# A change to a kernel

A Trainium2 kernel in raw Bass. Each change is traced through the code before it is run; then its result is given, and at the end why.

## The inputs

The reference program's inputs, by name, type and shape:

~~~text
x: float32 [1250, 512]
src: int32 [20000]
dst: int32 [20000]
L0_gnn_adj_norm_sp: float32 [1]
L0_gnn_W: float32 [512, 512]
L0_gnn_b: float32 [512]
L0_gnn_gamma: float32 [512]
L0_gnn_beta: float32 [512]
L0_ffn_router_w: float32 [512, 16]
L0_ffn_router_b: float32 [16]
L0_ffn_w1: float32 [16, 512, 256]
L0_ffn_b1: float32 [16, 256]
L0_ffn_w2: float32 [16, 256, 512]
L0_ffn_b2: float32 [16, 512]
L1_gnn_W_qkv: float32 [1536, 512]
L1_gnn_b_qkv: float32 [1536]
L1_gnn_W_ff: float32 [512, 512]
L1_gnn_b_ff: float32 [512]
L1_ffn_ln_scale: float32 [512]
L1_ffn_ln_bias: float32 [512]
L1_ffn_shared_in_w: float32 [2048, 512]
L1_ffn_shared_out_w: float32 [512, 1024]
L1_ffn_shared_out_b: float32 [512]
L1_ffn_expert_in_w: float32 [2048, 512]
L1_ffn_expert_out_weight: float32 [8, 512, 1024]
L1_ffn_expert_out_bias: float32 [8, 512]
L1_ffn_group_gate_w: float32 [2, 512]
L1_ffn_expert_gate_w: float32 [8, 512]
L1_ffn_group_bias: float32 [2]
L1_ffn_expert_bias: float32 [8]
~~~

## The kernel

This version passes the check below. Parts that the changes do not touch are left out, as marked.

~~~python
import numpy as np
import concourse.bass as bass
from concourse import mybir
from contextlib import ExitStack
F32 = mybir.dt.float32
F32R = mybir.dt.float32r
BF16 = mybir.dt.bfloat16
F16 = mybir.dt.float16
U16 = mybir.dt.uint16
I32 = mybir.dt.int32
ALU = mybir.AluOpType
ACT = mybir.ActivationFunctionType
AX = mybir.AxisListType
N = 1250
D = 512
E = 20000
TP = 125
NT = N // TP
ET = E // TP
DC = D // 128
SPANS = [(0, 500), (500, 500), (1000, 250)]
GROUPS = [(0, 4), (4, 4), (8, 2)]
EPS = 1e-5
WHOLE = 1.5 * 2.0 ** 23
FAR = 1.0e30
# ... lines 26 to 31 stand in the diff
TOP2 = 2
class OnChip:
    pass
def shared_memory(nc, *tiles):
    with ExitStack() as here:
        return [here.enter_context(nc.sbuf_tensor(n, s, t)) for n, s, t in tiles]
# ... lines 38 to 43 left out
def adjacency_stage(nc, k, d):
    ctx = ExitStack()
    sb = lambda n, s, t: ctx.enter_context(nc.sbuf_tensor(n, s, t))
    pb = lambda n, s, t: ctx.enter_context(nc.psum_tensor(n, s, t))
    sem = lambda n: nc.alloc_semaphore(name=n)
    HALF = ET // 2
    with ctx:
# ... lines 51 to 64 left out
        before = sb("before", [NT, NT], F32)
# ... lines 66 to 72 left out
        nodes_i = k.XT[0:TP, 2, :].bitcast(I32)
        counts = [k.XT[0:TP, p, :] for p in range(2)]
        pA = [pb(f"pA{p}", [128, 1536], F32) for p in range(2)]
        pT = [pb(f"pT{p}", [128, 512], F32) for p in range(2)]
# ... lines 77 to 98 left out
        with nc.Block() as block:
            @block.sync
            def _(sp):
# ... lines 102 to 107 left out
                sp.dma_start(k.RB[:, :], d["router_b"].rearrange("(a n) -> a n", a=1).to_broadcast([TP, R1])).then_inc(k.router_in, 16)
# ... lines 109 to 129 left out
            def _(dve):
# ... lines 131 to 140 left out
                nc.vector.tensor_scalar(tile_down[:, :], tile_up[:, :], -1.0, float(ET + 1), ALU.mult, ALU.add).then_inc(step, 1)
                nc.vector.tensor_scalar(first[:, 1:2], first[:, 0:1], float(TP - 1), None, ALU.add).then_inc(step, 1)
# ... lines 143 to 162 left out
                nc.vector.tensor_scalar(reach[:, 2:3], reach[:, 0:1], -1.0, float(ET), ALU.mult, ALU.add).then_inc(step, 1)
                dve.wait_ge(step, 13)
                nc.vector.tensor_scalar(reach[:, 2:3], reach[:, 2:3], float(ET - 1), None, ALU.min).then_inc(step, 1)
# ... lines 166 to 172 left out
                nc.vector.tensor_scalar(reach[:, 3:4], reach[:, 3:4], WHOLE, float(RING), ALU.subtract, ALU.mult).then_inc(reach_done, 1)
# ... lines 174 to 176 left out
                nc.vector.tensor_scalar(reach[:, 6:7], pT[0][0:NT, 510:511], float(ET), None, ALU.add).then_inc(step, 1)
# ... lines 178 to 299 left out
def normalise_rows_scalar(nc, k, act, s):
    act.wait_ge(s.moments, NT)
    nc.scalar.activation(k.STD[:, :], k.MV[:, :, 1], ACT.Sqrt, bias=k.EPSC[0:TP, 0:1]).then_inc(s.std, 1)
# ... lines 303 to 306 left out
class NextNorm:
    def __init__(self, sem, name, banks):
        self.banks = banks
        self.stats, self.moments, self.std, self.rstd = sem(name + "_stats"), sem(name + "_moments"), sem(name + "_std"), sem(name + "_rstd")
        self.rows, self.turned, self.taken = sem(name + "_rows"), sem(name + "_turned"), sem(name + "_taken")
    def vector(self, nc, k, dve, t):
        if t < NT:
            nc.vector.bn_stats(k.STATS[:, t, :], k.X[:, t, :]).then_inc(self.stats, 1)
            dve.wait_ge(self.stats, t + 1)
            nc.vector.bn_aggr(k.MV[:, t, :], k.STATS[:, t, :]).then_inc(self.moments, 1)
        if t > 0:
            dve.wait_ge(self.std, t)
            nc.vector.reciprocal(k.RSTD[:, t - 1:t], k.STD[:, t - 1:t]).then_inc(self.rstd, 1)
            dve.wait_ge(self.rstd, t)
            nc.vector.tensor_scalar(k.XN[:, t - 1, :], k.X[:, t - 1, :], k.MV[:, t - 1, 0:1], k.RSTD[:, t - 1:t],
                                    ALU.subtract, ALU.mult).then_inc(self.rows, 1)
    def scalar(self, nc, k, act, between=None):
        for t in range(NT + 2):
            if between and t:
                between(t - 1)
            if t < NT:
                act.wait_ge(self.moments, t + 1)
                nc.scalar.activation(k.STD[:, t:t + 1], k.MV[:, t, 1:2], ACT.Sqrt, bias=k.EPSC[0:TP, 0:1]).then_inc(self.std, 1)
            if t >= 2:
                act.wait_ge(self.turned, t - 1)
                nc.scalar.activation(k.XT[:, :, (t - 2) * TP:(t - 1) * TP],
                                     self.banks[(t - 2) % len(self.banks)][:, 0:DC * TP].rearrange("p (c n) -> p c n", n=TP),
                                     ACT.Copy).then_inc(self.taken, 1)
    def tensor(self, nc, k, pe, behind=None, ahead=None):
        for t in range(NT + 1):
            if ahead:
                ahead(t)
            if t < NT:
                pe.wait_ge(self.rows, t + 1)
                if t >= len(self.banks):
                    pe.wait_ge(self.taken, t - len(self.banks) + 1)
                for c in range(DC):
                    last = nc.tensor.transpose(self.banks[t % len(self.banks)][:, c * TP:(c + 1) * TP],
                                               k.XN[:, t, c * 128:(c + 1) * 128], k.IDENT[0:TP, 0:TP])
                last.then_inc(self.turned, 1)
            if behind and t:
                behind(t - 1)
def graph_stage(nc, k, d):
    ctx = ExitStack()
    pb = lambda n, s, t: ctx.enter_context(nc.psum_tensor(n, s, t))
    sem = lambda n: nc.alloc_semaphore(name=n)
    with ctx:
        bank = [pb(f"gbank{i}", [128, 512], F32) for i in range(6)]
# ... lines 355 to 368 left out
        squared, std_done, gain, scaled, back_mm, added = sem("squared"), sem("std_done"), sem("gain"), sem("scaled"), sem("back_mm"), sem("added")
        nextnorm = NextNorm(sem, "m", bank[0:4])
        rows_stored, blank, blanked = sem("rows_stored"), sem("blank"), sem("blanked")
        BLANK = ctx.enter_context(nc.sbuf_tensor("BLANK", [128, D], F32))
        with nc.Block() as block:
            @block.sync
            def _(sp):
                sp.wait_ge(blank, 1)
                sp.dma_start(k.rows_out[0:halves_max(R1, TOP1) * HALF_ROWS, :].rearrange("(h p) c -> p h c", p=128),
                             BLANK[:, :].unsqueeze(1).to_broadcast([128, halves_max(R1, TOP1), D])).then_inc(blanked, 16)
                for part in (k.f_rows_in[:, 0:D], k.f_rows_in[:, D:H2], k.f_rows_out):
                    sp.dma_start(part.rearrange("(h p) c -> p h c", p=128),
                                 BLANK[:, :].unsqueeze(1).to_broadcast([128, part.shape[0] // 128, D])).then_inc(blanked, 16)
                for t in range(NT):
                    sp.wait_ge(nextnorm.rows, t + 1)
# ... lines 384 to 387 left out
            def _(dve):
# ... lines 389 to 423 left out
                nc.vector.tensor_tensor(k.LG[:, :, :], bank[5][0:TP, 0:NT * R1].rearrange("p (t e) -> p t e", e=R1),
                                        k.RB[:, :].unsqueeze(1).to_broadcast([TP, NT, R1]), ALU.add).then_inc(added, 1)
            @block.scalar
            def _(act):
# ... lines 428 to 439 left out
                for n in range(3 * DC):
                    f, (c0, w) = n // 3, SPANS[n % 3]
                    act.wait_ge(z_mm, n + 1)
                    nc.scalar.activation(k.ZT[:, f, c0:c0 + w], bank[n % 6][:, 0:w], ACT.Identity, bias=SHIFT[:, f:f + 1]).then_inc(z_taken, 1)
# ... lines 444 to 449 left out
                nc.scalar.activation(VAR[:, :], VAR[:, :], ACT.Sqrt, bias=k.EPSC[:, 0:1], scale=1.0 / N).then_inc(std_done, 1)
                act.wait_ge(gain, 2)
                act.wait_ge(z_taken, 3 * DC)
                def scale(i, f):
                    c0, w = SPANS[i]
                    nc.scalar.activation(k.ZT[:, f, c0:c0 + w], k.ZT[:, f, c0:c0 + w], ACT.Identity, bias=k.COLS[:, 2, f:f + 1],
                                         scale=GAIN[:, f:f + 1]).then_inc(scaled, 1)
# ... lines 457 to 467 left out
            def _(pe):
# ... lines 469 to 496 left out
                def turn_back(t):
                    for i in range(t * TP // 500, (t * TP + TP - 1) // 500 + 1):
                        pe.wait_ge(scaled, DC * (i + 1))
# ... lines 500 to 504 left out
                def route(t):
                    pe.wait_ge(nextnorm.taken, t + 1)
# ... lines 507 to 527 left out
class Sorted:
    def __init__(self, nc, k, ctx, name, experts, top):
        sb = lambda n, s, t: ctx.enter_context(nc.sbuf_tensor(name + n, s, t))
        sem = lambda n: nc.alloc_semaphore(name=name + n)
# ... lines 532 to 564 left out
    def tensor(self, nc, pe, k, places, totals):
        R = self.R
        pe.wait_ge(self.lower_done, 8)
        pe.wait_ge(self.selected, 1)
        flat = self.SEL16[:, :, :].rearrange("p t e -> p (t e)")
        for t in range(NT):
            last = nc.tensor.matmul(totals[:, 0:R], self.ONE[:, :], self.SEL16[:, t, :], start=t == 0, stop=t == NT - 1)
        last.then_inc(self.counted, 1)
        nc.tensor.matmul(places[0:TP, 0:NT * R], self.EARLIER[:, :], flat, start=True, stop=False)
        for s in range(1, NT):
            last = nc.tensor.matmul(places[0:TP, s * R:NT * R], self.ONE[:, 0:TP], flat[:, 0:(NT - s) * R], start=False, stop=s == NT - 1)
        last.then_inc(self.counted, 1)
    def vector(self, nc, dve, places, totals):
# ... lines 578 to 602 left out
        chain(nc.vector.scalar_tensor_tensor(out=self.SLOT[:, :, :], in0=self.TAB[0:TP, 1, :].unsqueeze(1).to_broadcast([TP, NT, R]),
                                             scalar=float(HALF_ROWS), in1=places[0:TP, 0:NT * R].rearrange("p (t e) -> p t e", e=R),
# ... lines 605 to 607 left out
        slot = self.SLOT[:, :, :].rearrange("p t e -> p (t e)").unsqueeze(1).to_broadcast([TP, K, NT * R])
# ... lines 609 to 612 left out
    def weigh(self, nc, dve, weighed, before):
# ... lines 614 to 616 left out
        gate = self.GATE[:, :, :].rearrange("p t e -> p (t e)").unsqueeze(1).to_broadcast([TP, K, NT * R])
# ... lines 618 to 628 left out
def mixture_stage(nc, k, d):
    ctx = ExitStack()
    sb = lambda n, s, t: ctx.enter_context(nc.sbuf_tensor(n, s, t))
    pb = lambda n, s, t: ctx.enter_context(nc.psum_tensor(n, s, t))
    sem = lambda n: nc.alloc_semaphore(name=n)
    HC = H1 // 128
# ... lines 635 to 642 left out
    with ctx:
# ... lines 644 to 646 left out
        BIAS = sb("BIAS", [128, HC, HM], F32)
# ... lines 648 to 669 left out
        TURN_I = sb("TURN_I", [1, 2], I32)
        THEN = sb("THEN", [128, LAST], I32)
        LG = k.LG
        GT = sb("GT", [R1, N], F32)
        COL = sb("COL", [TP, 3, NT], F32)
# ... lines 675 to 681 stand in the diff
        settled, numbered, passed = sem("m_settled"), sem("m_numbered"), sem("m_passed")
        hot, numbered_hot, who_mm, who_ready = sem("hot"), sem("numbered_hot"), sem("who_mm"), sem("who_ready")
        b1_in, tail_in = sem("b1_in"), sem("tail_in")
        row_in, gathered, chosen = [sem(f"row_in{i}") for i in range(RING)], sem("gathered"), sem("chosen")
# ... lines 686 to 694 left out
        with nc.Block() as block:
# ... lines 696 to 723 left out
            @block.gpsimd
            def _(pool):
                pool.memset(WHO[:, :], 0).then_inc(numbered, 1)
# ... lines 727 to 732 stand in the diff
                pool.wait_ge(settled, TURN_AT + 5)
                turn = last_turn(pool)
                pool.wait_ge(who_ready, 1)
# ... lines 736 to 741 left out
                pool.tensor_copy(THEN[:, :], WHO[:, bass.ds(turn, LAST)]).then_inc(chosen, 1)
# ... lines 743 to 747 left out
                with pool.Fori(RING, turn, RING) as n:
# ... lines 749 to 758 left out
                pool.wait_ge(row_in[RING - 1], 4 * turn)
# ... lines 760 to 773 left out
            def _(dve):
# ... lines 775 to 778 left out
                for e in range(R1):
                    if e:
                        nc.vector.tensor_tensor(BEAT[:, :, e, 0:e], LG[:, :, 0:e], LG[:, :, e:e + 1].to_broadcast([TP, NT, e]),
                                                ALU.is_ge).then_inc(settled, 1)
                    nc.vector.tensor_tensor(BEAT[:, :, e, e:R1], LG[:, :, e:R1], LG[:, :, e:e + 1].to_broadcast([TP, NT, R1 - e]),
# ... lines 784 to 791 left out
                nc.vector.tensor_tensor(LG[:, :, :], LG[:, :, :], COL[:, 0, :].unsqueeze(2).to_broadcast([TP, NT, R1]),
# ... lines 793 to 814 left out
                nc.vector.tensor_tensor(HOTA, COUNT[0:TP, 0:HM].unsqueeze(1).to_broadcast([TP, TOP1 * NT, HM]),
                                        PLACE[:, 0, :].unsqueeze(2).to_broadcast([TP, TOP1 * NT, HM]), ALU.is_equal).then_inc(hot, 1)
# ... lines 817 to 825 left out
                nc.vector.tensor_scalar(TURN[:, :], TURN[:, :], WHOLE, float(RING), ALU.subtract, ALU.mult).then_inc(settled, 1)
# ... lines 827 to 832 left out
                nc.vector.tensor_tensor(BEGUN[:, :, 0:R1], COUNT[:, 0:HM].unsqueeze(2).to_broadcast([128, HM, R1]),
                                        D1.TAB[:, 1, :].unsqueeze(1).to_broadcast([128, HM, R1]), ALU.is_ge).then_inc(settled, 1)
# ... lines 835 to 839 left out
                for h in range(HC):
                    nc.vector.tensor_tensor(OWNED, OWNER, B1[:, h, :].unsqueeze(1).to_broadcast([128, HM, R1]), ALU.mult).then_inc(settled, 1)
# ... lines 842 to 865 left out
            def _(act):
# ... lines 867 to 885 left out
                turn, ahead = last_turn(act), last_turn(act, 2)
# ... lines 887 to 892 left out
                def half(g, rows, which):
                    for h in range(HC):
                        act.wait_ge(hid_mm, HC * g + h + 1)
                        nc.scalar.activation(HID[:, h, :], hbank[h][:, 0:HALF_ROWS], ACT.Relu,
                                             bias=BIAS[:, h, bass.ds(g, 1)]).then_inc(hid_done, 1)
# ... lines 898 to 908 left out
                with act.Fori(0, ahead) as g:
                    half(g, SLOTS, bass.ds((g + 2) % RING, 1))
                with act.Fori(ahead, total) as g:
                    half(g, TAIL, bass.ds((g - ahead) % LAST, 1))
                nextnorm.scalar(nc, k, act)
            @block.tensor
            def _(pe):
# ... lines 916 to 922 left out
                def add_bias(t):
                    if 3 <= t < 7:
                        pe.wait_ge(bias_kept, t - 2)
                    bank = (hbank + ybank[0:1])[t % 3] if t < 7 else ybank[t - 6]
                    nc.tensor.matmul(bank[0:TP, :], GT[:, t * TP:(t + 1) * TP], k.B2[:, :], start=True, stop=True).then_inc(bias_mm, 1)
# ... lines 928 to 945 left out
                with pe.Fori(0, R1 // 2) as u:
                    for p in range(2):
                        halves, base = D1.halves(pe, 2 * u + p), D1.base(pe, 2 * u + p)
                        with pe.Fori(base, base + halves) as g:
# ... lines 950 to 956 left out
                            turn_slots(g + 1)
                            pe.wait_ge(y_copied, g + 1)
                            for h in range(HC):
# ... lines 960 to 967 stand in the diff
def attention_stage(nc, k, d):
    ctx = ExitStack()
    sb = lambda n, s, t: ctx.enter_context(nc.sbuf_tensor(n, s, t))
# ... lines 971 to 977 stand in the diff
    MASK, TURN, MULTIPLY, MESSAGE, OUT = 1, 3, 5, 6, 7
    PLACE = NT + 2
    LAST = HEADS * PLACE - 1 + OUT
    PREPARED = [LAST - 8, LAST - 7, LAST - 5, LAST - 3]
    def unit(s, stage):
# ... lines 983 to 991 stand in the diff
        V = sb("V", [TP, NT, 128], F32)
        VS = sb("VS", [TP, NT, 2, 2 * DK], F32R)
        PROB = [sb(f"PROB{p}", [TP, N], F32) for p in range(3)]
# ... lines 995 to 997 left out
        WFF = sb("WFF", [128, D], F32)
        WFFH = [sb(f"WFFH{p}", [128, D], F32R) for p in range(2)]
        WFFL = [sb(f"WFFL{p}", [128, D], F32R) for p in range(2)]
        OUTS = [sb(f"OUTS{p}", [TP, D], F32) for p in range(2)]
        TOP = sb("TOP", [TP, UNITS], F32)
        DEN = sb("DEN", [TP, UNITS], F32)
        score = pb("score", [128, 1536], F32)
# ... lines 1005 to 1015 stand in the diff
        den_step = sem("den_step")
        ff_mm, ff_scaled = sem("ff_mm"), sem("ff_scaled")
# ... lines 1018 to 1023 stand in the diff
            return turn[0:TP, 512 * b0:512 * (b0 + nb)].rearrange("p (b c) -> p b c", b=nb)[:, :, 0:w * TP].rearrange("p b (t n) -> p b t n", n=TP)
        def pt_tiles(part, u, t0, n):
            nb = (n + 3) // 4
            return pt(part, u, t0, n).rearrange("p (b t) n -> p b t n", b=nb)
        with nc.Block() as block:
            @block.sync
            def _(sp):
# ... lines 1031 to 1039 stand in the diff
                        j = g // 2 + 1
                        sp.wait_ge(v_mm, 3 * j)
                        sp.dma_start(k.WV[:, :, :], d["v_w"].rearrange("(c p) f -> p c f", p=128)[:, :, 128 * j:128 * (j + 1)]).then_inc(k.wv_in, 16)
                    if g + 2 < HEADS:
                        sp.wait_ge(proj_mm, 3 * g + 3)
                        sp.dma_start(k.WQK[g % 2][:, :, :], d["qk_w"][g + 2].rearrange("(c p) f -> p c f", p=128)).then_inc(k.wqk_in[g % 2], 16)
                    if g + 1 < HEADS:
                        sp.wait_ge(wff_low, g + 1)
                        load_ff(g + 1)
                sp.wait_ge(proj_mm, 3 * HEADS)
                for j, row in enumerate((d["ln_scale"], d["ln_bias"])):
                    sp.dma_start(k.LNROWS[:, j, :], row.rearrange("(a n) -> a n", a=1).to_broadcast([TP, D])).then_inc(k.scale_in, 16)
                sp.wait_ge(v_mm, 3 * HEADS // 2)
                sp.dma_start(k.GW[:, :, :], d["gate_w"].rearrange("(c p) e -> p c e", p=128)).then_inc(k.gate_in, 16)
                sp.dma_start(k.GB[:, :], d["gate_b"].rearrange("(a n) -> a n", a=1).to_broadcast([TP, G2 + R2])).then_inc(k.gate_in, 16)
                for h in range(2):
                    if h:
                        sp.wait_ge(masked, UNITS - NT + 3)
                    for q in range(2):
                        c0 = H2 * q + 512 * h
                        sp.dma_start(k.WEX[:, h, q, :, :], d["in_w"][1, :, c0:c0 + 512].rearrange("(c p) f -> p c f", p=128)).then_inc(k.wex_in[h], 16)
# ... lines 1061 to 1080 stand in the diff
                    else:
                        for t in range(NT):
                            add_out(NT * (g - 1) + t)
                for p in range(2):
# ... lines 1085 to 1092 stand in the diff
                        if j and i == 0:
                            dve.wait_ge(v_low, j)
                        nc.vector.tensor_tensor(V[:, t0:t0 + n, :], score[0:TP, 512 * i:512 * i + 128 * n].rearrange("p (t c) -> p t c", c=128),
                                                BV[:, 128 * j:128 * (j + 1)].unsqueeze(1).to_broadcast([TP, n, 128]), ALU.add).then_inc(v_biased, 1)
                def qk_rest(g, spans):
# ... lines 1098 to 1106 stand in the diff
                    if u >= 3:
                        dve.wait_ge(turned, 2 * (u - 3) + 2)
                    nc.vector.tensor_tensor_reduce(out=five(PROB[u % 3][:, :]), in0=blocks5(score[0:TP, 0:1280]), in1=five(k.NM[:, u % NT, :]),
                                                   scale=1.0, scalar=0.01 * FAR, op0=ALU.add, op1=ALU.min,
                                                   accum_out=TOP[:, u:u + 1]).then_inc(masked, 1)
# ... lines 1112 to 1116 left out
                def message_rest(p):
# ... lines 1118 to 1120 left out
                    nc.vector.tensor_tensor(MTL[p % 2][:, :], message[:, 0:2 * TP], MTH[p % 2][:, :], ALU.subtract).then_inc(msg_low, 1)
# ... lines 1122 to 1133 left out
                def v_rest(j):
                    dve.wait_ge(v_high, 2 * j + 2)
                    if j:
                        dve.wait_ge(msg_mm, NT * j)
                    for h in range(2):
                        last = nc.vector.tensor_tensor(VS[:, :, h, DOWN], V[:, :, DK * h:DK * (h + 1)], VS[:, :, h, UP], ALU.subtract)
                    last.then_inc(v_low, 1)
                def finish(u):
# ... lines 1142 to 1145 left out
                    nc.vector.scalar_tensor_tensor(out=k.X[:, t, :], in0=ff[0:TP, :], scalar=DEN[:, u:u + 1], in1=k.X[:, t, :],
# ... lines 1147 to 1155 left out
                for s in range(LAST + 1):
# ... lines 1157 to 1172 left out
                    if g < HEADS:
# ... lines 1174 to 1176 left out
                            qk_rest(g, SHARES[t])
                        if t == 3:
                            ff_rest(g)
                        if t == 4 and g % 2 == 0:
# ... lines 1181 to 1195 stand in the diff
                    nc.scalar.activation(PROB[u % 3][:, :], PROB[u % 3][:, :], ACT.Exp, bias=TOP[:, u:u + 1], scale=-1.0,
                                         accum_out=DEN[:, u:u + 1]).then_inc(exped, 1)
                def scale_out(u):
# ... lines 1199 to 1202 left out
                    nc.scalar.activation(OUTS[u % 2][:, :], ff[0:TP, :], ACT.Copy, scale=DEN[:, u:u + 1]).then_inc(ff_scaled, 1)
                def message_first(p):
# ... lines 1205 to 1207 left out
                    nc.scalar.activation(MTH[p % 2][:, :], message[:, 0:2 * TP], ACT.Copy).then_inc(msg_high, 1)
# ... lines 1209 to 1219 left out
                def v_first(j):
                    act.wait_ge(v_biased, 3 * j + 3)
                    if j:
                        act.wait_ge(msg_mm, NT * j)
                    for h in range(2):
                        nc.scalar.activation(VS[:, :, h, UP], V[:, :, DK * h:DK * (h + 1)], ACT.Copy).then_inc(v_high, 1)
                def expert_high(i):
                    act.wait_ge(k.wex_in[i // 2], 32)
                    act.wait_ge(masked, UNITS - 4 if i < 2 else UNITS)
                    nc.scalar.activation(k.WEXHIGH[:, i // 2, i % 2, :, :], k.WEX[:, i // 2, i % 2, :, :], ACT.Copy).then_inc(k.wex_high, 1)
                for s in range(LAST + 1):
# ... lines 1231 to 1241 left out
                    if g < HEADS:
# ... lines 1243 to 1250 left out
                act.wait_ge(k.moments, NT // 2)
                nc.scalar.activation(k.STD[:, 0:NT // 2], k.MV[:, 0:NT // 2, 1], ACT.Sqrt, bias=k.EPSQ[0:TP, 0:1], scale=1.0 + EPS).then_inc(k.std, 1)
            @block.tensor
# ... lines 1254 to 1261 stand in the diff
                            for c in range(DC):
                                last = nc.tensor.matmul(score[0:TP, col:col + 128], k.XT[:, c, (t0 + t) * TP:(t0 + t + 1) * TP],
# ... lines 1264 to 1272 stand in the diff
                            pe.wait_ge(v_biased, 3 * (g // 2) + i + 1)
                        for c in range(DC):
                            last = nc.tensor.matmul(score[:, 512 * i:512 * i + w], k.WQK[g % 2][:, c, :], k.XT[:, c, c0:c0 + w],
                                                    start=c == 0, stop=c == DC - 1)
                        last.then_inc(proj_mm, 1)
                def scores(u):
                    g, t = divmod(u, NT)
# ... lines 1280 to 1285 stand in the diff
                        col = c0 * 256 // 250
                        for part, K in enumerate((KHIGH, KLOW)):
                            last = nc.tensor.matmul(blocks5(score[0:TP, col:col + w * 256 // 250]), Q[:, t * TP:(t + 1) * TP],
                                                    five(K[:, c0:c0 + w]), start=part == 0, stop=part == 1)
                    last.then_inc(score_mm, 1)
                def out(u):
# ... lines 1292 to 1297 left out
                    for part, (M, W) in enumerate(((MTH, WFFH), (MTL, WFFH), (MTH, WFFL))):
                        last = nc.tensor.matmul(ff[0:TP, :], M[p % 2][:, mine], W[g % 2][:, :], start=part == 0, stop=part == 2)
                    last.then_inc(ff_mm, 1)
                def multiply(p, second):
                    h = p // (NT // 2) % 2
                    if not second:
                        pe.wait_ge(prob_low, 4 * p + 4)
                        pe.wait_ge(v_low, p // NT + 1)
                        if p:
                            pe.wait_ge(msg_low, p)
                    for q in range(5 * second, 5 * second + 5):
                        for part, P in enumerate((k.PTH, PTL)):
                            last = nc.tensor.matmul(message[:, 0:2 * TP], VS[:, q, h, :], P[p % 2][:, q, :],
# ... lines 1311 to 1321 left out
                for s in range(LAST + 1):
# ... lines 1323 to 1325 left out
                    if unit(s, OUT) is not None:
                        out(unit(s, OUT))
                    for late in range(2):
# ... lines 1329 to 1335 stand in the diff
                            project_qk(g, SHARES[t])
                    if unit(s, 0) is not None:
                        scores(unit(s, 0))
def feedforward_stage(nc, k, d):
    ctx = ExitStack()
    sb = lambda n, s, t: ctx.enter_context(nc.sbuf_tensor(n, s, t))
    pb = lambda n, s, t: ctx.enter_context(nc.psum_tensor(n, s, t))
    sem = lambda n: nc.alloc_semaphore(name=n)
    HC = H2 // 128
# ... lines 1345 to 1353 left out
    with ctx:
        SKIP = NT * D - DC * N
        XT, _, MID, WIN0, WIN1 = shared_memory(
# ... lines 1357 to 1364 left out
        _, HIDLATE, WSHARED, _, RES = shared_memory(
# ... lines 1366 to 1374 left out
        HID = lambda j, c0, w: HIDFIRST[:, j, c0:c0 + w] if j < 2 else HIDLATE[:, j - 2, c0:c0 + w]
# ... lines 1376 to 1386 left out
        D2 = Sorted(nc, k, ctx, "f_", R2, TOP2)
        bank = [pb(f"fbank{i}", [128, 512], F32) for i in range(6)]
        Y = pb("fy", [128, 2, 512], F32)
        gate_bank = Y[:, 1, :]
        turned_bank = [Y[:, 0, :], bank[4][:, :], Y[:, 0, :], bank[5][:, :], Y[:, 0, :], bank[0][:, :], bank[1][:, :], Y[:, 0, :], bank[2][:, :], bank[3][:, :]]
        rstd, centred, rows_done = sem("f_rstd"), sem("f_centred"), sem("f_rows_done")
        turned, taken = sem("f_turned"), sem("f_taken")
        bias_in, lower_done = sem("f_bias_in"), sem("f_lower")
# ... lines 1395 to 1410 left out
        half = lambda h: slice(HC // 2 * h, HC // 2 * (h + 1))
# ... lines 1412 to 1415 left out
        with nc.Block() as block:
            @block.sync
            def _(sp):
# ... lines 1419 to 1421 left out
                sp.dma_start(EB[0:R2, :], d["expert_out_b"]).then_inc(bias_in, 16)
                sp.dma_start(EB[R2:R2 + 1, :], d["shared_out_b"].rearrange("(a n) -> a n", a=1)).then_inc(bias_in, 16)
# ... lines 1424 to 1457 left out
            def _(pool):
# ... lines 1459 to 1463 left out
                for h in range(2):
                    pool.dma_start(WRAW[:, half(h), :], woutv[1][:, half(h), :]).then_inc(raw_in[h], 16)
# ... lines 1466 to 1473 left out
                for h in range(2):
                    pool.wait_ge(w_low, h + 1)
                    pool.dma_start(WRAW[:, half(h), :], woutv[2][:, half(h), :]).then_inc(raw_in[h], 16)
                for e in range(1, R2):
# ... lines 1478 to 1482 left out
                    for h in range(2):
                        pool.wait_ge(raw_in[h], 16 * (e + 1))
                        pool.tensor_copy(WHIGH[e % 2][:, half(h), :], WRAW[:, half(h), :]).then_inc(w_high, 1)
# ... lines 1486 to 1489 left out
                        if e + 1 < R2:
                            pool.dma_start(WRAW[:, half(h), :], woutv[e + 2][:, half(h), :]).then_inc(raw_in[h], 16)
# ... lines 1492 to 1506 left out
            def _(dve):
# ... lines 1508 to 1615 left out
                def weights_low(e):
                    for h in range(2):
                        dve.wait_ge(w_high, 2 * e + h + 1)
                        nc.vector.tensor_tensor(WLOW[e % 2][:, half(h), :], WRAW[:, half(h), :], WHIGH[e % 2][:, half(h), :], ALU.subtract).then_inc(w_low, 1)
                def shared_rows(j):
                    for i, (c0, w) in enumerate(SPANS):
# ... lines 1622 to 1625 left out
                        nc.vector.tensor_tensor(HID(j, c0, w), SILU[m % 2][:, 0:w], bank[2 * b + 1][:, 0:w], ALU.mult).then_inc(hid_done, 1)
# ... lines 1627 to 1634 left out
                def slots_low_part(g, q):
                    dve.wait_ge(slots_high[q], g + 1)
                    nc.vector.tensor_tensor(SLOW[:, half(q), :], bank[q][:, :].rearrange("p (c n) -> p c n", n=128),
                                            SHIGH[:, half(q), :], ALU.subtract).then_inc(slots_low[q], 1)
# ... lines 1639 to 1661 left out
                for t in range(NT):
                    dve.wait_ge(shared_mm, t + 1)
                    nc.vector.tensor_tensor(k.X[:, t, :], k.X[:, t, :], bank[2 + t % 4][0:TP, :], ALU.add).then_inc(shared_added, 1)
            @block.scalar
            def _(act):
                def keep_rows(t):
                    act.wait_ge(turned, t + 1)
                    turned_rows = turned_bank[t][:, 0:DC * TP].rearrange("p (c n) -> p c n", n=TP)
                    nc.scalar.activation(XT[:, :, t * TP:(t + 1) * TP], turned_rows, ACT.Copy).then_inc(taken, 1)
                    nc.scalar.activation(XHIGH[:, :, t * TP:(t + 1) * TP], turned_rows, ACT.Copy).then_inc(x_high, 1)
                rest = slice(NT // 2, NT)
                nc.scalar.activation(k.STD[:, rest], k.MV[:, rest, 1], ACT.Sqrt, bias=k.EPSQ[0:TP, 0:1], scale=1.0 + EPS).then_inc(k.std, 1)
# ... lines 1674 to 1678 left out
                for m in range(ER):
# ... lines 1680 to 1685 left out
                    nc.scalar.activation(SILU[m % 2][0:TP, :], bank[2 * (m % 3)][0:TP, :], ACT.Silu).then_inc(ex_silu, 1)
# ... lines 1687 to 1692 left out
                def weights_high(e):
                    for h in range(2):
                        act.wait_ge(raw_in[h], 16 * (e + 1))
                        nc.scalar.activation(WHIGH[e % 2][:, half(h), :], WRAW[:, half(h), :], ACT.Copy).then_inc(w_high, 1)
                def shared_rows(j):
                    for i, (c0, w) in enumerate(SPANS):
# ... lines 1699 to 1705 left out
                        nc.scalar.activation(SILU[m % 2][:, 0:w], bank[2 * b][:, 0:w], ACT.Silu).then_inc(silu_done, 1)
# ... lines 1707 to 1710 left out
                def slots_high_part(g, q):
                    act.wait_ge(slots_turned[q], g + 1)
                    nc.scalar.activation(SHIGH[:, half(q), :], bank[q][:, :].rearrange("p (c n) -> p c n", n=128), ACT.Copy).then_inc(slots_high[q], 1)
# ... lines 1714 to 1733 left out
                for g, (t0, n) in enumerate(GROUPS):
                    act.wait_ge(cnt_turned, g + 1)
                    nc.scalar.activation(CT[0:R2, t0 * TP:(t0 + n) * TP], (bank[0:2] + [Y[:, 0, :]])[g][0:R2, 0:n * TP], ACT.Copy).then_inc(cnt_copied, 1)
            @block.tensor
            def _(pe):
                LATER = {2: 1, 4: 3, 7: 5}
                def turn(t):
# ... lines 1741 to 1765 left out
                def gate(t):
                    pe.wait_ge(taken, t + 1)
# ... lines 1768 to 1785 left out
                def shared_rows(j):
                    pe.wait_ge(win_high, j + 1)
                    pe.wait_ge(win_low, j + 1)
                    for i, (c0, w) in enumerate(SPANS):
# ... lines 1790 to 1795 left out
                        for s in range(2):
                            for part, (W, T) in enumerate(((WINHIGH, XHIGH), (WINHIGH, XLOW), (WINLOW, XHIGH))):
                                for c in range(DC):
                                    last = nc.tensor.matmul(bank[2 * b + s][:, 0:w], W[j % 2][:, s, c, :], T[:, c, c0:c0 + w],
# ... lines 1800 to 1805 left out
                def turn_slots(g, q):
                    pe.wait_ge(slots_in[q], 16 * g + 16)
                    for c in range(HC // 2):
                        last = nc.tensor.transpose(bank[q][:, c * 128:(c + 1) * 128], SLOTS[:, q, c * 128:(c + 1) * 128], k.IDENT[:, :])
# ... lines 1810 to 1829 left out
                pe.wait_ge(bias_in, 32)
                pe.wait_ge(shared_in, 16)
                pe.wait_ge(hid_done, 3 * HC)
                for g, (t0, n) in enumerate(GROUPS):
                    for t in range(n):
                        last = nc.tensor.transpose((bank[0:2] + [Y[:, 0, :]])[g][0:R2, t * TP:(t + 1) * TP], D2.SEL[:, t0 + t, :], k.IDENT[0:TP, 0:TP])
                    last.then_inc(cnt_turned, 1)
                for t in range(NT):
                    if t >= 4:
                        pe.wait_ge(shared_added, t - 3)
                    for j in range(HC):
                        nc.tensor.matmul(bank[2 + t % 4][0:TP, :], HID(j, t * TP, TP), WSHARED[:, j, :], start=j == 0, stop=False)
                    if t == 0:
                        pe.wait_ge(cnt_copied, 3)
                    nc.tensor.matmul(bank[2 + t % 4][0:TP, :], CT[:, t * TP:(t + 1) * TP], EB[:, :], start=False, stop=True).then_inc(shared_mm, 1)
# ... lines 1845 to 1847 left out
def program(nc, d):
    with ExitStack() as ctx:
        sb = lambda n, s, t: ctx.enter_context(nc.sbuf_tensor(n, s, t))
# ... lines 1851 to 1857 left out
        k.rows = nc.dram_tensor("m_rows", (N, D), F32, kind="Internal").ap()
# ... lines 1859 to 1862 left out
        k.STD = sb("STD", [TP, NT], F32)
        k.RSTD = sb("RSTD", [TP, NT], F32)
        k.wqk_in = [ctx.enter_context(nc.semaphore(f"wqk_in{p}")) for p in range(2)]
# ... lines 1866 to 1871 stand in the diff
        with ExitStack() as graph:
            with ExitStack() as rows:
                k.XN = rows.enter_context(nc.sbuf_tensor("XN", [TP, NT, D], F32))
            k.PTH = [graph.enter_context(nc.sbuf_tensor(f"PTH{p}", [TP, NT, 2 * TP], F32R)) for p in range(2)]
            graph.enter_context(nc.sbuf_tensor("rows_end", [TP, NT * D - 4 * NT * TP], F32))
            k.XT = graph.enter_context(nc.sbuf_tensor("XT", [128, DC, N], F32))
            k.NM = graph.enter_context(nc.sbuf_tensor("NM", [TP, NT, N], F32))
            k.RW = graph.enter_context(nc.sbuf_tensor("RW", [128, DC, R1], F32))
            k.RB = graph.enter_context(nc.sbuf_tensor("RB", [TP, R1], F32))
            k.LG = graph.enter_context(nc.sbuf_tensor("LG", [TP, NT, R1], F32))
            k.B2 = graph.enter_context(nc.sbuf_tensor("B2", [R1, D], F32))
            with ExitStack() as gnn:
                k.ZT, = shared_memory(nc, ("ZT", [128, DC, N], F32))
                k.AT = gnn.enter_context(nc.sbuf_tensor("AT", [TP, NT, N], F32))
                k.WT = gnn.enter_context(nc.sbuf_tensor("WT", [128, DC, D], F32))
                k.COLS = gnn.enter_context(nc.sbuf_tensor("COLS", [128, 3, DC], F32))
# ... lines 1888 to 1890 left out
                graph_stage(nc, k, d)
                nc.clear_and_free_semaphores(nc.allocated_since(before))
                nc.all_engine_barrier()
# ... lines 1894 to 1899 stand in the diff
            for first, last in runs(used):
                nc.gpsimd.sem_clear(range(first, last + 1))
            attention_stage(nc, k, d)
            nc.extend_free_semaphores(used)
        feedforward_stage(nc, k, d)
def layout(nc, inputs):
    arrays = {
        "x": inputs["x"], "src": inputs["src"], "dst": inputs["dst"],
        "gnn_w": inputs["L0_gnn_W"].T,
        "gnn_cols": np.stack([inputs["L0_gnn_b"], inputs["L0_gnn_gamma"], inputs["L0_gnn_beta"]]).reshape(3, DC, 128).transpose(2, 0, 1),
# ... lines 1910 to 1913 left out
    wqkv = inputs["L1_gnn_W_qkv"].reshape(3, HEADS, DK, D)
    bqkv = inputs["L1_gnn_b_qkv"].reshape(3, HEADS, DK)
    arrays |= {
        "qk_w": wqkv[0:2].transpose(1, 3, 0, 2).reshape(HEADS, D, 2 * DK), "v_w": wqkv[2].reshape(D, D).T,
        "qk_b": bqkv[0:2].transpose(0, 2, 1).reshape(2 * DK, HEADS), "v_b": bqkv[2].reshape(D),
        "ff_w": inputs["L1_gnn_W_ff"].T, "ff_b": inputs["L1_gnn_b_ff"],
    }
    rows = lambda w: w.T[None]
    arrays |= {
        "in_w": np.concatenate([rows(inputs["L1_ffn_shared_in_w"]), rows(inputs["L1_ffn_expert_in_w"])]),
        "out_w": np.concatenate([rows(inputs["L1_ffn_shared_out_w"]), inputs["L1_ffn_expert_out_weight"].transpose(0, 2, 1)]),
        "gate_w": np.concatenate([inputs["L1_ffn_group_gate_w"], inputs["L1_ffn_expert_gate_w"]]).T,
        "gate_b": np.concatenate([inputs["L1_ffn_group_bias"], inputs["L1_ffn_expert_bias"]]),
# ... lines 1927 to 1930 left out
    for name, a in arrays.items():
        arrays[name] = a = np.ascontiguousarray(a)
# ... lines 1933 to 1944 left out
~~~

## The check

Each version is built for the chip and then run in the instruction-level simulator with its race detector on. The run must end, and the outputs must be finite and agree with the reference within bounds. A version can fail by a data race, a semaphore race, a deadlock, NaN or inf, wrong values, a read of memory that it has not written, or a refusal by the build. The simulator fills memory that was never written with NaN and refuses most reads of bytes that still belong to an earlier tile.

## Change 1, to the kernel above

~~~diff
--- before.py
+++ after.py
@@ -26,6 +26,7 @@
 R1, H1 = 16, 256
 TOP1 = 4
 HEADS, DK = 8, 64
+SCALE = 1.0 / float(np.sqrt(DK))
 H2 = 1024
 G2, EG2 = 2, 4
 R2 = G2 * EG2
@@ -675,7 +676,7 @@
         D1 = Sorted(nc, k, ctx, "m_", R1, TOP1)
         bank = [pb(f"mbank{i}", [128, 512], F32) for i in range(8)]
         ybank, tbank, hbank = bank[0:4], bank[4:6], bank[6:8]
-        nextnorm = NextNorm(sem, "a", bank[0:4])
+        nextnorm = NextNorm(sem, "a", bank[3:5])
         w_ready = [sem(f"w_ready{p}") for p in range(2)]
         vstep, shifted, exped = sem("m_vstep"), sem("shifted"), sem("exped")
         gates_turned, gates_copied, bias_mm, bias_kept, bias_added = sem("gates_turned"), sem("gates_copied"), sem("bias_mm"), sem("bias_kept"), sem("bias_added")
@@ -727,6 +728,10 @@
                 pool.iota(COUNT_I[:, :], pattern=[[1, HALF_ROWS]], base=0, channel_multiplier=0).then_inc(numbered, 1)
                 pool.iota(TOKEN_I[:, :], pattern=[[TP, NT]], base=0, channel_multiplier=1).then_inc(numbered, 1)
                 D1.gpsimd(nc, pool)
+                pool.wait_ge(k.bias_in, 48)
+                pool.tensor_scalar(k.BQK[0:DK, :], k.BQK[0:DK, :], -SCALE, None, ALU.mult).then_inc(k.scaled, 1)
+                pool.wait_ge(k.wqk_in[0], 16)
+                pool.tensor_scalar(k.WQK[0][:, :, 0:DK], k.WQK[0][:, :, 0:DK], -SCALE, None, ALU.mult).then_inc(k.scaled, 1)
                 pool.wait_ge(D1.table_done, 1)
                 total = D1.total(pool)
                 stored = [D1.base(pool, R1 - TOP1 + r + 1) for r in range(TOP1 - 1)] + [total]
@@ -960,8 +965,26 @@
                                 pe.wait_ge(hid_done, HC * g + h + 1)
                                 last = nc.tensor.matmul(ybank[0][:, :], HID[:, h, :], W2[p][:, h, :], start=h == 0, stop=h == HC - 1)
                             last.then_inc(y_mm, 1)
-                nextnorm.tensor(nc, k, pe)
+                def project_first(t):
+                    pe.wait_ge(nextnorm.taken, t + 1)
+                    if t == 0:
+                        pe.wait_ge(k.wv_in, 16)
+                        pe.wait_ge(k.scaled, 2)
+                    i = t // 4
+                    for c in range(DC):
+                        last = nc.tensor.matmul(bank[i][0:TP, 128 * (t % 4):128 * (t % 4 + 1)], k.XT[:, c, t * TP:(t + 1) * TP], k.WV[:, c, :],
+                                                start=c == 0, stop=c == DC - 1)
+                    if t in (3, 7, 9):
+                        last.then_inc(k.v_mm, 1)
+                        c0, w = SPANS[i]
+                        for c in range(DC):
+                            last = nc.tensor.matmul(bank[5 + i][:, 0:w], k.WQK[0][:, c, :], k.XT[:, c, c0:c0 + w], start=c == 0, stop=c == DC - 1)
+                        last.then_inc(k.proj_mm, 1)
+                nextnorm.tensor(nc, k, pe, project_first)
 def load_projections(sp, k, d):
+    sp.dma_start(k.BQK[:, :], d["qk_b"]).then_inc(k.bias_in, 16)
+    sp.dma_start(k.BV[:, :], d["v_b"].rearrange("(a n) -> a n", a=1).to_broadcast([TP, D])).then_inc(k.bias_in, 16)
+    sp.dma_start(k.BFF[:, :], d["ff_b"].rearrange("(a n) -> a n", a=1).to_broadcast([TP, D])).then_inc(k.bias_in, 16)
     for g in range(2):
         sp.dma_start(k.WQK[g][:, :, :], d["qk_w"][g].rearrange("(c p) f -> p c f", p=128)).then_inc(k.wqk_in[g], 16)
     sp.dma_start(k.WV[:, :, :], d["v_w"].rearrange("(c p) f -> p c f", p=128)[:, :, 0:128]).then_inc(k.wv_in, 16)
@@ -971,7 +994,6 @@
     pb = lambda n, s, t: ctx.enter_context(nc.psum_tensor(n, s, t))
     sem = lambda n: nc.alloc_semaphore(name="t_" + n)
     UNITS = HEADS * NT
-    SCALE = 1.0 / float(np.sqrt(DK))
     UP, DOWN = slice(0, DK), slice(DK, 2 * DK)
     HALVES = [(0, 8), (8, 2)]
     SHARES = [(0,), (1, 2)]
@@ -983,9 +1005,7 @@
         g, t = divmod(s - stage, PLACE)
         return NT * g + t - 2 if 0 <= g < HEADS and t >= 2 else None
     with ctx:
-        BQK = sb("BQK", [128, HEADS], F32)
-        BV = sb("BV", [TP, D], F32)
-        BFF = sb("BFF", [TP, D], F32)
+        BQK, BV, BFF = k.BQK, k.BV, k.BFF
         Q = sb("Q", [128, N], F32R)
         KHIGH = sb("KHIGH", [128, N], F32R)
         KLOW = sb("KLOW", [128, N], F32R)
@@ -1005,11 +1025,12 @@
         turn = pb("turn", [128, 1536], F32)
         message = pb("message", [128, 512], F32)
         ff = pb("ff", [128, D], F32)
-        bias_in, zeroed_scaled = sem("bias_in"), sem("zeroed_scaled")
+        zeroed_scaled = sem("zeroed_scaled")
         bff_added = sem("bff_added")
         wff_in, wff_high, wff_low = sem("wff_in"), sem("wff_high"), sem("wff_low")
-        v_mm, v_biased, v_high, v_low = sem("v_mm"), sem("v_biased"), sem("v_high"), sem("v_low")
-        proj_mm, qk_high, qk_low = sem("proj_mm"), sem("qk_high"), sem("qk_low")
+        v_mm, proj_mm = k.v_mm, k.proj_mm
+        v_biased, v_high, v_low = sem("v_biased"), sem("v_high"), sem("v_low")
+        qk_high, qk_low = sem("qk_high"), sem("qk_low")
         score_mm, masked, exped = sem("score_mm"), sem("masked"), sem("exped")
         turned, prob_high, prob_low = sem("turned"), sem("prob_high"), sem("prob_low")
         msg_mm, msg_high, msg_low = sem("msg_mm"), sem("msg_high"), sem("msg_low")
@@ -1018,6 +1039,9 @@
         out_added = [sem(f"out_added{p}") for p in range(2)]
         pt = lambda part, u, t0, n: part[u // 2 % 2][:, t0:t0 + n, TP * (u % 2):TP * (u % 2 + 1)]
         turn_tile = lambda t: turn[0:TP, 512 * (t // 4) + TP * (t % 4):512 * (t // 4) + TP * (t % 4 + 1)]
+        def projected(g, i, half, w):
+            bank = (turn[:, 1024:1536], message, ff)[i] if g == 0 else score[:, 512 * i:512 * (i + 1)]
+            return bank[half, 0:w]
         def turn_tiles(t0, n):
             b0, nb = t0 // 4, (n + 3) // 4
             w = min(n, 4)
@@ -1031,9 +1055,6 @@
                 def load_ff(g):
                     for half in (UP, DOWN):
                         sp.dma_start(WFF[half, :], d["ff_w"][DK * g:DK * (g + 1), :]).then_inc(wff_in, 16)
-                sp.dma_start(BQK[:, :], d["qk_b"]).then_inc(bias_in, 16)
-                sp.dma_start(BV[:, :], d["v_b"].rearrange("(a n) -> a n", a=1).to_broadcast([TP, D])).then_inc(bias_in, 16)
-                sp.dma_start(BFF[:, :], d["ff_b"].rearrange("(a n) -> a n", a=1).to_broadcast([TP, D])).then_inc(bias_in, 16)
                 load_ff(0)
                 for g in range(HEADS):
                     if g % 2 == 0 and g + 2 < HEADS:
@@ -1061,20 +1082,18 @@
             @block.gpsimd
             def _(pool):
                 pool.memset(KLOW[DOWN, :].bitcast(F32), 0.0).then_inc(zeroed_scaled, 1)
-                pool.wait_ge(bias_in, 48)
-                pool.wait_ge(zeroed_scaled, 1)
-                pool.tensor_scalar(BQK[UP, :], BQK[UP, :], -SCALE, None, ALU.mult).then_inc(zeroed_scaled, 1)
                 def add_out(u):
                     pool.wait_ge(ff_scaled, u + 1)
                     if u >= NT:
                         pool.wait_ge(out_added[u % 2], 16 * ((u - NT) // 2 + 1))
                     pool.dma_start(k.X[:, u % NT, :], OUTS[u % 2][:, :], accum_op=ALU.add).then_inc(out_added[u % 2], 16)
                 for g in range(HEADS):
-                    pool.wait_ge(k.wqk_in[g % 2], 16 * (g // 2 + 1))
-                    pool.wait_ge(zeroed_scaled, g + 2)
-                    if g == 1:
-                        pool.wait_ge(bff_added, NT)
-                    pool.tensor_scalar(k.WQK[g % 2][:, :, UP], k.WQK[g % 2][:, :, UP], -SCALE, None, ALU.mult).then_inc(zeroed_scaled, 1)
+                    if g:
+                        pool.wait_ge(k.wqk_in[g % 2], 16 * (g // 2 + 1))
+                        pool.wait_ge(zeroed_scaled, g)
+                        if g == 1:
+                            pool.wait_ge(bff_added, NT)
+                        pool.tensor_scalar(k.WQK[g % 2][:, :, UP], k.WQK[g % 2][:, :, UP], -SCALE, None, ALU.mult).then_inc(zeroed_scaled, 1)
                     if g == 0:
                         for t in range(NT):
                             pool.tensor_tensor(k.X[:, t, :], k.X[:, t, :], BFF[:, :], ALU.add).then_inc(bff_added, 1)
@@ -1085,8 +1104,8 @@
                     pool.wait_ge(out_added[p], 16 * len(range(p, UNITS - NT, 2)))
             @block.vector
             def _(dve):
-                dve.wait_ge(bias_in, 48)
-                dve.wait_ge(zeroed_scaled, 2)
+                dve.wait_ge(k.bias_in, 48)
+                dve.wait_ge(k.scaled, 2)
                 def v_bias(j):
                     for i, (t0, n) in enumerate(GROUPS):
                         dve.wait_ge(v_mm, 3 * j + i + 1)
@@ -1098,9 +1117,9 @@
                     for i in spans:
                         c0, w = SPANS[i]
                         dve.wait_ge(qk_high, 9 * g + 3 * i + 3)
-                        nc.vector.scalar_tensor_tensor(out=Q[DOWN, c0:c0 + w], in0=score[UP, 512 * i:512 * i + w], scalar=BQK[UP, g:g + 1],
+                        nc.vector.scalar_tensor_tensor(out=Q[DOWN, c0:c0 + w], in0=projected(g, i, UP, w), scalar=BQK[UP, g:g + 1],
                                                        in1=Q[UP, c0:c0 + w], op0=ALU.add, op1=ALU.subtract).then_inc(qk_low, 1)
-                        nc.vector.scalar_tensor_tensor(out=KLOW[UP, c0:c0 + w], in0=score[DOWN, 512 * i:512 * i + w], scalar=BQK[DOWN, g:g + 1],
+                        nc.vector.scalar_tensor_tensor(out=KLOW[UP, c0:c0 + w], in0=projected(g, i, DOWN, w), scalar=BQK[DOWN, g:g + 1],
                                                        in1=KHIGH[DOWN, c0:c0 + w], op0=ALU.add, op1=ALU.subtract).then_inc(qk_low, 1)
                 def mask(u):
                     dve.wait_ge(score_mm, u + 1)
@@ -1181,15 +1200,15 @@
                             v_rest(g // 2)
             @block.scalar
             def _(act):
-                act.wait_ge(bias_in, 48)
-                act.wait_ge(zeroed_scaled, 2)
+                act.wait_ge(k.bias_in, 48)
+                act.wait_ge(k.scaled, 2)
                 def qk_first(g, spans):
                     for i in spans:
                         c0, w = SPANS[i]
                         act.wait_ge(proj_mm, 3 * g + i + 1)
-                        nc.scalar.activation(Q[UP, c0:c0 + w], score[UP, 512 * i:512 * i + w], ACT.Identity, bias=BQK[UP, g:g + 1]).then_inc(qk_high, 1)
+                        nc.scalar.activation(Q[UP, c0:c0 + w], projected(g, i, UP, w), ACT.Identity, bias=BQK[UP, g:g + 1]).then_inc(qk_high, 1)
                         for half in (DOWN, UP):
-                            nc.scalar.activation(KHIGH[half, c0:c0 + w], score[DOWN, 512 * i:512 * i + w], ACT.Identity,
+                            nc.scalar.activation(KHIGH[half, c0:c0 + w], projected(g, i, DOWN, w), ACT.Identity,
                                                  bias=BQK[DOWN, g:g + 1]).then_inc(qk_high, 1)
                 def exponent(u):
                     act.wait_ge(masked, u + 1)
@@ -1254,8 +1273,7 @@
             def _(pe):
                 def project_v(j):
                     pe.wait_ge(k.wv_in, 16 * (j + 1))
-                    if j:
-                        pe.wait_ge(masked, 2 * NT * j)
+                    pe.wait_ge(masked, 2 * NT * j)
                     for t0, n in GROUPS:
                         for t in range(n):
                             col = 128 * (t0 + t)
@@ -1264,9 +1282,8 @@
                                                         k.WV[:, c, :], start=c == 0, stop=c == DC - 1)
                         last.then_inc(v_mm, 1)
                 def project_qk(g, spans):
-                    pe.wait_ge(zeroed_scaled, g + 3)
-                    if g:
-                        pe.wait_ge(masked, NT * g)
+                    pe.wait_ge(zeroed_scaled, g + 1)
+                    pe.wait_ge(masked, NT * g)
                     for i in spans:
                         c0, w = SPANS[i]
                         if g % 2 == 0:
@@ -1280,6 +1297,9 @@
                     if t == 0:
                         pe.wait_ge(qk_high, 9 * g + 9)
                         pe.wait_ge(qk_low, 6 * g + 6)
+                        if g == 0:
+                            pe.wait_ge(zeroed_scaled, 1)
+                            pe.wait_ge(v_biased, 3)
                     else:
                         pe.wait_ge(masked, u)
                     for c0, w in SPANS:
@@ -1329,7 +1349,7 @@
                         u = unit(s, MULTIPLY + late)
                         if u is not None and u % 2 == 0:
                             multiply(u // 2, late)
-                    if g < HEADS:
+                    if 0 < g < HEADS:
                         if t == 0 and g % 2 == 0:
                             project_v(g // 2)
                         if t < 2:
@@ -1866,6 +1886,7 @@
         k.wv_in = ctx.enter_context(nc.semaphore("wv_in"))
         k.wex_in = [ctx.enter_context(nc.semaphore(f"wex_in{h}")) for h in range(H2 // 512)]
         k.wex_high, k.wex_low, k.scale_in, k.gate_in = (ctx.enter_context(nc.semaphore(n)) for n in ("wex_high", "wex_low", "f_scale_in", "f_gate_in"))
+        k.bias_in, k.scaled, k.v_mm, k.proj_mm = (ctx.enter_context(nc.semaphore(n)) for n in ("t_bias_in", "t_scaled", "t_v_mm", "t_proj_mm"))
         k.stats, k.moments, k.std = (ctx.enter_context(nc.semaphore(n)) for n in ("f_stats", "f_moments", "f_std"))
         k.WEX, k.WEXHIGH = shared_memory(nc, gap("before_wex", NT * D), ("WEX", [128, H2 // 512, 2, DC, 512], F32), ("WEXHIGH", [128, H2 // 512, 2, DC, 512], F32R))[1:]
         k.WEXLOW = shared_memory(nc, gap("before_low", NT * D), ("WEXLOW", [128, H2 // 512, 2, DC, 512], F32R))[1]
@@ -1894,6 +1915,9 @@
             k.LNROWS, k.GW, k.GB = shared_memory(nc, ("LNROWS", [TP, 2, D], F32), ("GW", [128, DC, G2 + R2], F32), ("GB", [TP, G2 + R2], F32))
             k.WQK = [graph.enter_context(nc.sbuf_tensor(f"WQK{p}", [128, DC, 128], F32)) for p in range(2)]
             k.WV = graph.enter_context(nc.sbuf_tensor("WV", [128, DC, 128], F32))
+            k.BQK = graph.enter_context(nc.sbuf_tensor("BQK", [128, HEADS], F32))
+            k.BV = graph.enter_context(nc.sbuf_tensor("BV", [TP, D], F32))
+            k.BFF = graph.enter_context(nc.sbuf_tensor("BFF", [TP, D], F32))
             before = nc.snapshot_sems()
             mixture_stage(nc, k, d)
             used = sorted(nc.allocated_since(before))
~~~

### Trace

1. The hunks in order.
 - `SCALE` becomes a module constant.
 - Mixture `nextnorm` goes from `bank[0:4]` to `bank[3:5]`.
 - The mixture gpsimd stream gains waits on `k.bias_in`, `k.wqk_in[0]` and two scalings counted in `k.scaled`.
 - `project_first` puts V tiles in banks 0-2 and head 0's Q/K in banks 5-7, counting `k.v_mm` and `k.proj_mm`. `load_projections` gains three bias loads.
 - The attention stage takes `BQK, BV, BFF`, `v_mm` and `proj_mm` from `k`. `projected()` picks the bank, the bias DMAs go, and `zeroed_scaled` is renumbered.
 - `project_v` and `project_qk` run for `0 < g` only. `scores(0)` gains two waits.
 - `program` adds four semaphores and three tiles.

2. `SCALE` uses `DK` and `np`, both defined above it. `load_projections` uses `k.BQK`, allocated before `mixture_stage` is called. No name is used before it exists.

3. NextNorm on two banks: tile t goes to `banks[t % 2]`.
 - PE at t=2 waits `taken >= 1`, so tile 0 was copied out of bank 3. At t=5 it waits 4 (tile 3, bank 4). At t=9 it waits 8 (tile 7, bank 4).
 - ACT reads `banks[(t - 2) % 2]` for tile t-2, the same bank. The reuse closes.

4. Does `behind` close a cycle? PE trip t issues tile t, then `project_first(t-1)` waits `taken >= t`.
 - That copy is on ACT trip t+1, which first needs `moments >= t+2` and then `turned >= t`.
 - DVE reaches moments t+2 on its trip t+1, after `std >= t`, which ACT gave on trip t-1.
 - PE's own `rows >= t+1` needs `std >= t+1`, from ACT trip t. ACT trip t-1 needed only `turned >= t-2`.
 - Last trip: PE t=10 calls `project_first(9)`, needing taken 10, from ACT trip 11, which needs turned 10, already issued. No cycle.

5. `project_first` data. At t=3 the span is (0, 500), tiles 0-3, and taken is 4. At t=7 it is (500, 500), tiles 4-7, taken 8. At t=9 it is (1000, 250), taken 10. V tile t goes to bank t//4, column 128*(t%4), ending at column 512 at most. Operands are written by ACT (`k.XT`), by DMA (`k.WV`, wait 16) and by the scaled `k.WQK[0]` (wait scaled 2). Totals are `v_mm` 3 and `proj_mm` 3.

6. Accumulation bits: each V tile's four-matmul group closes before the next `start` in that bank. The Trainium skill's PSUM page says such a start clears bits and not data, so finished columns survive. Q/K groups have one bank each.

7. Are banks 0-2 and 5-7 free in the mixture? The earlier uses are `ybank[0]`, `tbank`, `hbank` and the bias tiles, with `ybank[t - 6]` for t = 7..9.
 - ACT's last reads of `hbank` gate `hid_done`, on which PE waits before the y matmuls. The code that copies y and combines rows is left out, but X must hold those rows before `rows` counts.
 - One tighter point is bank 3: it held bias tile 9 and is now written once `rows >= 1`, where before it was written after `rows >= 4`. The reader is in lines left out.
 - The earlier version wrote bank 1 (bias tile 7) after `rows >= 2` with no other printed wait, so a read deferred to tile 7's own final combine is excluded. A group read before the norm loop fits. No fault is shown, but some doubt stays.

8. PSUM collisions during the overlap: PE writes 3/4 alternately, 0-2 and 5-7. ACT reads only a bank of the pair whose transpose is done, and PE does not rewrite it before `taken`. The printed `NextNorm.vector` reads no PSUM.

9. Pool additions: the three bias DMAs give 48, and the wait asks for 48, so all three have landed. `WQK[0]`'s wait of 16 is its first load. SBUF operands with an immediate are legal on GpSimd. They touch different tiles, so they need no wait between them. Could SP be stuck ahead of `load_projections` on something Pool does later? The call stands in lines left out, so a deadlock there can be neither shown nor closed from print. The loads themselves contain no wait.

10. Layout across the stages: `mbank0..7` are the eight banks in order. In attention `score` is 0-2, `turn` 3-5, `message` 6, `ff` 7. `turn[:, 1024:1536]` is bank 5, so `projected(0, i)` is bank 5+i, where `bank[5 + i]` was written. V at `512 * i` of `score` is bank i. Both match. For g >= 1 `projected` returns the old score slice.

11. Do the semaphores survive? `used` is `nc.allocated_since(before)`, and the four are allocated in `program` before that snapshot, so `sem_clear` does not touch them. The names `t_v_mm`, `t_proj_mm` and `t_bias_in` no longer have a second allocation in the attention stage.

12. `zeroed_scaled`: memset gives 1. Pool at g=1 waits 1 and makes 2; at g=4 it waits 4 and makes 5; at g=7 it makes 8. `project_qk(g)` waits g+1: 2, 5, 8. The removed g=0 wait was also what covered `KLOW[DOWN]`; `scores(0)` now waits `zeroed_scaled >= 1`. That closes.

13. `scores(0)` overwrites banks 0-2 where V lay. The removed `project_qk(0)` carried the `v_biased` waits. `pe.wait_ge(v_biased, 3)` replaces them, and `v_bias(0)` gives exactly three. Does DVE produce them before `mask(0)`? The old Q/K projection for g=0 waited on the same counts before `qk_rest(0)` could run, so the DVE order already has them first.

14. Banks 5-7 are reused later by turns, messages and outputs. PE passes `qk_high >= 9` and `qk_low >= 6` before `scores(0)`, hence before any later write by PE. All reads of `projected(0, i)` are done by then. DVE starts span i only after ACT's three reads, and V biasing reads other banks.

15. SP in attention: g=0 waits `v_mm >= 3` and `proj_mm >= 3`, true at entry, and overwrites `WV` and `WQK[0]`. Their last readers for j=0 and g=0 were the mixture matmuls that raised these counts. `wqk_in[0]` then reaches 32, which Pool awaits at g=2. The later waits, `proj_mm` 24 and `v_mm` 12, still hold: 3+21 and 3+9.

16. Pool reads `BFF` at g=0 with no wait in attention, but the same queue passed `k.bias_in >= 48` in the mixture. ACT and DVE wait for 48 and `scaled` 2.

17. Space: `LNROWS` (4096 bytes) lies over `WQK`, and `GW`/`GB` (200 bytes) over the start of `WV`. The new tiles follow `WV` and are clear of both. In attention the total is unchanged. The mixture grows by 32+2048+2048 = 4128 bytes per partition; its total cannot be formed.

18. Weighing: every printed count, bank and span agrees. The riskiest new access is `scores(0)` over banks 0-2, closed by `pe.wait_ge(v_biased, 3)`. What remains is in unprinted lines: the reader of bias tile 9, SP's place for `load_projections`, and the mixture's space. The forecast is a pass.

Verdict before the run: it passes the check (chance of passing: 77 in 100).

### Result

The version read memory that it had not written, or went out of bounds.

~~~text
RuntimeError: Attempt to read data for psum tensor turn (id: 22) accessed memory that's potentially conflicting with
  - mbank5 (line 633, 
~~~

## Trying a fix

The message refuses a read through `turn` of bytes that still belong to `mbank5`; line 633 is the failing version's `pb` lambda in `mixture_stage`, and the text is cut after it. `project_first(3)` writes head 0's span 0 through `bank[5]`. In attention `projected(0, 0, ...)` reads bank 5 as `turn[:, 1024:1536]`, although nothing has yet been written through `turn`. Equal addresses do not pass ownership to the new tensor. The `bank = (turn[:, 1024:1536], message, ff)[i]` line set this off; `message` and `ff` repeat the slip for `mbank6` and `mbank7`. `v_bias(0)` repeats it through `score` for `mbank0` to `mbank2`, because `project_v(0)` was removed. The repair must read these six results through the tensors that wrote them, so the mixture hands `bank` on in `k`. Copying the results would add work.

~~~diff
--- before.py
+++ after.py
@@ -677,4 +677,5 @@
         bank = [pb(f"mbank{i}", [128, 512], F32) for i in range(8)]
         ybank, tbank, hbank = bank[0:4], bank[4:6], bank[6:8]
+        k.mbanks = bank
         nextnorm = NextNorm(sem, "a", bank[3:5])
         w_ready = [sem(f"w_ready{p}") for p in range(2)]
@@ -1041,5 +1042,5 @@
         turn_tile = lambda t: turn[0:TP, 512 * (t // 4) + TP * (t % 4):512 * (t // 4) + TP * (t % 4 + 1)]
         def projected(g, i, half, w):
-            bank = (turn[:, 1024:1536], message, ff)[i] if g == 0 else score[:, 512 * i:512 * (i + 1)]
+            bank = k.mbanks[5 + i] if g == 0 else score[:, 512 * i:512 * (i + 1)]
             return bank[half, 0:w]
         def turn_tiles(t0, n):
@@ -1112,5 +1113,6 @@
                         if j and i == 0:
                             dve.wait_ge(v_low, j)
-                        nc.vector.tensor_tensor(V[:, t0:t0 + n, :], score[0:TP, 512 * i:512 * i + 128 * n].rearrange("p (t c) -> p t c", c=128),
+                        source = k.mbanks[i] if j == 0 else score[:, 512 * i:512 * (i + 1)]
+                        nc.vector.tensor_tensor(V[:, t0:t0 + n, :], source[0:TP, 0:128 * n].rearrange("p (t c) -> p t c", c=128),
                                                 BV[:, 128 * j:128 * (j + 1)].unsqueeze(1).to_broadcast([TP, n, 128]), ALU.add).then_inc(v_biased, 1)
                 def qk_rest(g, spans):
~~~

All carried-over V, Q and K reads now name the tensor that wrote them. `scores(0)` waits for `qk_high`, `qk_low` and `v_biased` before the first write through the attention tensors, so no old bank is overwritten early. Using a handle after its context closes has a precedent in `k.XN`. No count or space total changes. The risk is that PSUM treats closed handles differently, or that unprinted lines hide a second fault; a pass is likelier. Chance of passing: 82 in 100.

The patched version failed with a data race.

~~~text
RaceCondition: Serialization hazard (Pool instruction with Q7 core 0 writing SBUF partitions 64-79 then Pool instruction with Q7 core 4 writing SBUF partitions 64-79): the earlier instruction is Pool instruction #158 and engine Pool is only synchronized with Pool instructions through #157 when the current instruction issues; two Q7 cores both reading, or both writing, the same 16 SBUF partitions at the same time can corrupt data and hang the Pool engine (seen on trn2 hardware). Make the Pool engine wait for the earlier instruction's completion before it issues the current one.
Earlier instruction:
I-3483 :  PL Memset out=[dt.float32@KLOW_set+80000:[[1250, 64], [1, 1250]]] mode=Const constant=0  update:S[t_zeroed_scaled]++1
Current instruction:
[cut]
~~~

### A second try, on top of the first

The ownership refusal is gone, and a second fault that it hid now shows. The message names Pool's memset of `KLOW[DOWN, :]`, with Pool known to be complete only through #157 while the memset is #158. The operand starts at partition 64, so core 0 writes partitions 64-79. The current instruction's text is cut; the next printed Pool instruction is the `tensor_tensor` on `k.X[:, 0, :]` with `BFF`. It starts at partition 0, so core 4 writes 64-79. Change 1 removed `pool.wait_ge(zeroed_scaled, 1)` with the old scaling and put the g = 0 wait under `if g:`. Pool must again wait for the memset, best directly after it. The two new mixture scalings both start at partition 0 and give each core the same partitions, so they need no such wait.

~~~diff
--- before.py
+++ after.py
@@ -1084,4 +1084,5 @@
             def _(pool):
                 pool.memset(KLOW[DOWN, :].bitcast(F32), 0.0).then_inc(zeroed_scaled, 1)
+                pool.wait_ge(zeroed_scaled, 1)
                 def add_out(u):
                     pool.wait_ge(ff_scaled, u + 1)
~~~

The memset itself raises `zeroed_scaled` to 1, so the wait always ends, and every core has finished before the first add on `k.X` issues. All later counts stay as they are: g = 1 still waits for 1 and makes 2. No space changes. The remaining risk is a third fault further into attention or in an unprinted line, since the run stopped early in that stage; the printed semaphore counts and operands give no sign of one. Chance of passing: 83 in 100.

The patched version passed the check.

The run confirms that the two patches together pass the check; the patched version was not run on a chip. The first patch changes the names under which the results are read and moves no data; it satisfies the check's ownership rule. The second patch cures the Pool hazard. The later wait holds Pool's first `BFF` addition until the memset ends, so that overlap is given up, as it was before the change. The first try's "must read these six results through the tensors that wrote them" is too strong: one allocation shared by both stages would satisfy ownership too.

## Why change 1 failed

The rule that decides the first refusal is in the check's text: most reads of bytes that still belong to an earlier tile are refused. Before the change, attention's PE projected head 0 into `score` itself and ACT and DVE read it there, so writer and reader shared one tensor.

On a chip, likely no harm from that first fault (not run): the Trainium skill's PSUM page treats banks as physical memory whose data persists, and the first message confirms the overlap.

The second rule is Pool's own. The Q7 cores are counted from an operand's start partition, and consecutive Pool instructions do not wait for each other. An instruction that starts at partition 64 and one that starts at 0 and reaches past partition 63 can therefore put two cores on the same 16 partitions at once, even when their tiles differ. That hazard is real on trn2. Before the change, the wait ahead of the `BQK` scaling kept the memset apart from all later Pool work.

The trace in hindsight. Step 10 went wrong: "`turn[:, 1024:1536]` is bank 5, so `projected(0, i)` is bank 5+i, where `bank[5 + i]` was written. V at `512 * i` of `score` is bank i. Both match." It compared addresses and assumed that equal addresses let data pass between two allocations. Asking who wrote `turn` under that name before ACT's first read gives no one.

Step 12 ended "That closes" once PE's read of `KLOW[DOWN]` had a wait, and did not ask what the removed wait did for Pool itself. Step 16 noted that Pool reads `BFF` "with no wait in attention" and checked only the data. Step 9's reason, "They touch different tiles, so they need no wait between them", is not sufficient on Pool; its two scalings are safe because both start at partition 0.

Step 2 tested Python names and not tile ownership. Step 18's "What remains is in unprinted lines" was false, since the deciding allocations and Pool instructions are printed. The counts in steps 5, 12, 15 and 17 recount correctly.

To carry over. When a change moves a producer into an earlier stage and leaves its consumer in a later one, check that both use the same allocation for each SBUF or PSUM operand. A matching bank number is not enough for this checker. When a wait on Pool is removed, also compare the start partitions of the Pool instructions that it kept apart, and the partitions that they share.
